# Last group's tensor-engine schedule: class-value matmuls redistributed, early share cut from 11 pairs to 5, and filler matmuls added before the first probability transpose

A Trainium2 kernel in raw Bass, reviewed for correctness before it was run.

## The reference

~~~python
import numpy as np
import jax
import jax.numpy as jnp
def _softmax(x, axis=-1):
    return jax.nn.softmax(x, axis=axis)
def _gelu(x):
    return jax.nn.gelu(x, approximate=True)
def _silu(x):
    return jax.nn.silu(x)
def _sigmoid(x):
    return jax.nn.sigmoid(x)
def _layernorm(x, axis=-1, eps=1e-05):
    m = jnp.mean(x, axis=axis, keepdims=True)
    v = jnp.var(x, axis=axis, keepdims=True)
    return (x - m) / jnp.sqrt(v + eps)
def _scatter_add(tgt, idx, src, axis=0):
    return tgt.at[idx].add(src)
def _segment_sum(src, seg, n):
    return jax.ops.segment_sum(src, seg, n)
kernel_name = 'mk_vit_tower_d1_tok_img512_r4_c966cf'
def setup_inputs(seed: int=0):
    np.random.seed(seed)
    _w = jnp.asarray
    def _rec_inputs():
        import jax
        import jax.numpy as jnp
        _rk = jax.random.key(seed)
        x = -0.000147625 + 0.999875 * jax.random.normal(jax.random.fold_in(_rk, 1), (64, 3, 224, 224), jnp.float32)
        return x
    x = _rec_inputs()
    def _L0_tok_setup():
        import jax, jax.numpy as jnp
        import numpy as np
        N_PATCHES = 8
        PATCH = 28
        C = 3
        IN_D = C * PATCH * PATCH
        HID = 128
        SEQ = N_PATCHES * N_PATCHES + 1
        def _positional_embedding(seq_len, dim):
            i = np.arange(seq_len)[:, None].astype(np.float32)
            j = np.arange(dim)[None, :].astype(np.float32)
            ang = i / np.power(100000.0, j / dim)
            pe = np.where(j % 2 == 0, np.sin(ang), np.cos(ang))
            return jnp.asarray(pe, dtype=jnp.float32)
        key = jax.random.key(seed)
        k1, k2, k3, k4 = jax.random.split(key, 4)
        B = 64
        X = jax.random.normal(k1, (B, C, 224, 224), dtype=jnp.float32)
        bound = 1.0 / np.sqrt(IN_D)
        W = jax.random.uniform(k2, (HID, IN_D), minval=-bound, maxval=bound, dtype=jnp.float32)
        b = jax.random.uniform(k3, (HID,), minval=-bound, maxval=bound, dtype=jnp.float32)
        class_token = jax.random.uniform(k4, (1, HID), dtype=jnp.float32)
        pos_embed = _positional_embedding(SEQ, HID)
        return {'X': X, 'W': W, 'b': b, 'class_token': class_token, 'pos_embed': pos_embed}
    _L0_tok_all = _L0_tok_setup()
    _L0_tok_in = {k: v for k, v in _L0_tok_all.items() if k in ('W', 'b', 'class_token', 'pos_embed')}
    del _L0_tok_all
    def _L0_attn_setup():
        import jax, jax.numpy as jnp
        import numpy as np
        D_MODEL = 128
        N_HEADS = 8
        D_HEAD = D_MODEL // N_HEADS
        EPS = 1e-06
        def _split_heads(t, B, S):
            return t.reshape(B, S, N_HEADS, D_HEAD).transpose(0, 2, 1, 3)
        def _reference_tuple_inner(x, Wq, bq, Wk, bk, Wv, bv, Wo, bo):
            B, S, _ = x.shape
            q = _split_heads(x @ Wq.T + bq, B, S)
            k = _split_heads(x @ Wk.T + bk, B, S)
            v = _split_heads(x @ Wv.T + bv, B, S)
            q = jax.nn.relu(q)
            k = jax.nn.relu(k)
            k_sum = k.sum(axis=-1, keepdims=True)
            attn = jnp.einsum('bhnd,bhmd->bhnm', q, k) / (k_sum + EPS)
            attn = jax.nn.softmax(attn, axis=-1)
            out = jnp.einsum('bhnm,bhmd->bhnd', attn, v)
            out = out.transpose(0, 2, 1, 3).reshape(B, S, D_MODEL)
            return (out @ Wo.T + bo, attn)
        key = jax.random.key(seed)
        ks = jax.random.split(key, 9)
        B, S = (2, 512)
        scale = 0.02
        x = jax.random.normal(ks[0], (B, S, D_MODEL), dtype=jnp.float32)
        Wq = jax.random.normal(ks[1], (D_MODEL, D_MODEL), dtype=jnp.float32) * scale
        Wk = jax.random.normal(ks[2], (D_MODEL, D_MODEL), dtype=jnp.float32) * scale
        Wv = jax.random.normal(ks[3], (D_MODEL, D_MODEL), dtype=jnp.float32) * scale
        Wo = jax.random.normal(ks[4], (D_MODEL, D_MODEL), dtype=jnp.float32) * scale
        bq = jax.random.normal(ks[5], (D_MODEL,), dtype=jnp.float32) * scale
        bk = jax.random.normal(ks[6], (D_MODEL,), dtype=jnp.float32) * scale
        bv = jax.random.normal(ks[7], (D_MODEL,), dtype=jnp.float32) * scale
        bo = jax.random.normal(ks[8], (D_MODEL,), dtype=jnp.float32) * scale
        return {'x': x, 'Wq': Wq, 'bq': bq, 'Wk': Wk, 'bk': bk, 'Wv': Wv, 'bv': bv, 'Wo': Wo, 'bo': bo}
    _L0_attn_all = _L0_attn_setup()
    _L0_attn_in = {k: v for k, v in _L0_attn_all.items() if k in ('Wq', 'bq', 'Wk', 'bk', 'Wv', 'bv', 'Wo', 'bo')}
    del _L0_attn_all
    def _L0_ffn_setup():
        import jax, jax.numpy as jnp
        import numpy as np
        B, T, C = (8, 256, 128)
        H = 256
        G, EG = (2, 4)
        E = G * EG
        K = 2
        LN_EPS = 1e-05
        def _swiglu(x):
            a, b = jnp.split(x, 2, axis=-1)
            return jax.nn.silu(a) * b
        key = jax.random.key(seed)
        ks = jax.random.split(key, 8)
        n = lambda k, shape, s: jax.random.normal(k, shape, dtype=jnp.float32) * s
        return {'x': n(ks[0], (B, T, C), 1.0), 'ln_scale': jnp.ones((C,), jnp.float32), 'ln_bias': jnp.zeros((C,), jnp.float32), 'shared_in_w': n(ks[1], (2 * H, C), 0.02), 'shared_out_w': n(ks[2], (C, H), 0.02), 'shared_out_b': jnp.zeros((C,), jnp.float32), 'expert_in_w': n(ks[3], (2 * H, C), 0.02), 'expert_out_weight': n(ks[4], (E, C, H), 0.02), 'expert_out_bias': jnp.zeros((E, C), jnp.float32), 'group_gate_w': n(ks[5], (G, C), 0.02), 'expert_gate_w': n(ks[6], (E, C), 0.02), 'group_bias': jnp.zeros((G,), jnp.float32), 'expert_bias': jnp.zeros((E,), jnp.float32)}
    _L0_ffn_all = _L0_ffn_setup()
    _L0_ffn_in = {k: v for k, v in _L0_ffn_all.items() if k in ('ln_scale', 'ln_bias', 'shared_in_w', 'shared_out_w', 'shared_out_b', 'expert_in_w', 'expert_out_weight', 'expert_out_bias', 'group_gate_w', 'expert_gate_w', 'group_bias', 'expert_bias')}
    del _L0_ffn_all
    return {'x': x, 'L0_tok_W': _L0_tok_in['W'], 'L0_tok_b': _L0_tok_in['b'], 'L0_tok_class_token': _L0_tok_in['class_token'], 'L0_tok_pos_embed': _L0_tok_in['pos_embed'], 'L0_attn_Wq': _L0_attn_in['Wq'], 'L0_attn_bq': _L0_attn_in['bq'], 'L0_attn_Wk': _L0_attn_in['Wk'], 'L0_attn_bk': _L0_attn_in['bk'], 'L0_attn_Wv': _L0_attn_in['Wv'], 'L0_attn_bv': _L0_attn_in['bv'], 'L0_attn_Wo': _L0_attn_in['Wo'], 'L0_attn_bo': _L0_attn_in['bo'], 'L0_ffn_ln_scale': _L0_ffn_in['ln_scale'], 'L0_ffn_ln_bias': _L0_ffn_in['ln_bias'], 'L0_ffn_shared_in_w': _L0_ffn_in['shared_in_w'], 'L0_ffn_shared_out_w': _L0_ffn_in['shared_out_w'], 'L0_ffn_shared_out_b': _L0_ffn_in['shared_out_b'], 'L0_ffn_expert_in_w': _L0_ffn_in['expert_in_w'], 'L0_ffn_expert_out_weight': _L0_ffn_in['expert_out_weight'], 'L0_ffn_expert_out_bias': _L0_ffn_in['expert_out_bias'], 'L0_ffn_group_gate_w': _L0_ffn_in['group_gate_w'], 'L0_ffn_expert_gate_w': _L0_ffn_in['expert_gate_w'], 'L0_ffn_group_bias': _L0_ffn_in['group_bias'], 'L0_ffn_expert_bias': _L0_ffn_in['expert_bias']}
def reference(x, L0_tok_W, L0_tok_b, L0_tok_class_token, L0_tok_pos_embed, L0_attn_Wq, L0_attn_bq, L0_attn_Wk, L0_attn_bk, L0_attn_Wv, L0_attn_bv, L0_attn_Wo, L0_attn_bo, L0_ffn_ln_scale, L0_ffn_ln_bias, L0_ffn_shared_in_w, L0_ffn_shared_out_w, L0_ffn_shared_out_b, L0_ffn_expert_in_w, L0_ffn_expert_out_weight, L0_ffn_expert_out_bias, L0_ffn_group_gate_w, L0_ffn_expert_gate_w, L0_ffn_group_bias, L0_ffn_expert_bias):
    import jax
    import jax.numpy as jnp
    def _L0_tok_ref(X, W, b, class_token, pos_embed):
        import jax, jax.numpy as jnp
        import numpy as np
        N_PATCHES = 8
        PATCH = 28
        C = 3
        IN_D = C * PATCH * PATCH
        HID = 128
        SEQ = N_PATCHES * N_PATCHES + 1
        def _positional_embedding(seq_len, dim):
            i = np.arange(seq_len)[:, None].astype(np.float32)
            j = np.arange(dim)[None, :].astype(np.float32)
            ang = i / np.power(100000.0, j / dim)
            pe = np.where(j % 2 == 0, np.sin(ang), np.cos(ang))
            return jnp.asarray(pe, dtype=jnp.float32)
        B = X.shape[0]
        patches = X.reshape(B, C, N_PATCHES, PATCH, N_PATCHES, PATCH)
        patches = patches.transpose(0, 2, 4, 1, 3, 5).reshape(B, N_PATCHES * N_PATCHES, IN_D)
        tokens = jnp.einsum('bpi,hi->bph', patches, W) + b
        cls = jnp.broadcast_to(class_token[None, :, :], (B, 1, HID))
        tokens = jnp.concatenate([cls, tokens], axis=1)
        return tokens * pos_embed[None, :, :]
    def _L0_attn_ref(x, Wq, bq, Wk, bk, Wv, bv, Wo, bo):
        import jax, jax.numpy as jnp
        import numpy as np
        D_MODEL = 128
        N_HEADS = 8
        D_HEAD = D_MODEL // N_HEADS
        EPS = 1e-06
        def _split_heads(t, B, S):
            return t.reshape(B, S, N_HEADS, D_HEAD).transpose(0, 2, 1, 3)
        def _reference_tuple_inner(x, Wq, bq, Wk, bk, Wv, bv, Wo, bo):
            B, S, _ = x.shape
            q = _split_heads(x @ Wq.T + bq, B, S)
            k = _split_heads(x @ Wk.T + bk, B, S)
            v = _split_heads(x @ Wv.T + bv, B, S)
            q = jax.nn.relu(q)
            k = jax.nn.relu(k)
            k_sum = k.sum(axis=-1, keepdims=True)
            attn = jnp.einsum('bhnd,bhmd->bhnm', q, k) / (k_sum + EPS)
            attn = jax.nn.softmax(attn, axis=-1)
            out = jnp.einsum('bhnm,bhmd->bhnd', attn, v)
            out = out.transpose(0, 2, 1, 3).reshape(B, S, D_MODEL)
            return (out @ Wo.T + bo, attn)
        return _reference_tuple_inner(x, Wq, bq, Wk, bk, Wv, bv, Wo, bo)[0]
    def _L0_ffn_ref(x, ln_scale, ln_bias, shared_in_w, shared_out_w, shared_out_b, expert_in_w, expert_out_weight, expert_out_bias, group_gate_w, expert_gate_w, group_bias, expert_bias):
        import jax, jax.numpy as jnp
        import numpy as np
        B, T, C = (8, 256, 128)
        H = 256
        G, EG = (2, 4)
        E = G * EG
        K = 2
        LN_EPS = 1e-05
        def _swiglu(x):
            a, b = jnp.split(x, 2, axis=-1)
            return jax.nn.silu(a) * b
        Bx, Tx, Cx = x.shape
        S = Bx * Tx
        flat = x.reshape(S, Cx)
        mu = flat.mean(-1, keepdims=True)
        var = ((flat - mu) ** 2).mean(-1, keepdims=True)
        flat = (flat - mu) * jax.lax.rsqrt(var + LN_EPS) * ln_scale + ln_bias
        h_shared = _swiglu(flat @ shared_in_w.T)
        out_shared = h_shared @ shared_out_w.T + shared_out_b
        g_logits = flat @ group_gate_w.T + group_bias
        g_idx = jnp.argmax(g_logits, axis=-1)
        e_logits = (flat @ expert_gate_w.T).reshape(S, G, EG)
        e_sel = jnp.take_along_axis(e_logits, g_idx[:, None, None], axis=1)[:, 0, :]
        e_sel = e_sel + expert_bias.reshape(G, EG)[g_idx]
        e_probs = jax.nn.softmax(e_sel, axis=-1)
        topv, topi = jax.lax.top_k(e_probs, K)
        topv = topv / (topv.sum(-1, keepdims=True) + 1e-08)
        disp = g_idx[:, None] * EG + topi
        h_expert = _swiglu(flat @ expert_in_w.T)
        rows = jnp.arange(S)[:, None]
        comb = jnp.zeros((S, E), flat.dtype).at[rows, disp].add(topv)
        cnt = jnp.zeros((S, E), flat.dtype).at[rows, disp].add(1.0)
        routed = cnt @ expert_out_bias
        for e in range(E):
            routed = routed + comb[:, e:e + 1] * (h_expert @ expert_out_weight[e].T)
        return (out_shared + routed).reshape(Bx, Tx, Cx)
    h = _L0_tok_ref(x, L0_tok_W, L0_tok_b, L0_tok_class_token, L0_tok_pos_embed)
    h = h + _L0_attn_ref(_layernorm(h, axis=-1), L0_attn_Wq, L0_attn_bq, L0_attn_Wk, L0_attn_bk, L0_attn_Wv, L0_attn_bv, L0_attn_Wo, L0_attn_bo)
    h = h + _L0_ffn_ref(_layernorm(h, axis=-1), L0_ffn_ln_scale, L0_ffn_ln_bias, L0_ffn_shared_in_w, L0_ffn_shared_out_w, L0_ffn_shared_out_b, L0_ffn_expert_in_w, L0_ffn_expert_out_weight, L0_ffn_expert_out_bias, L0_ffn_group_gate_w, L0_ffn_expert_gate_w, L0_ffn_group_bias, L0_ffn_expert_bias)
    return h
_drawn_inputs = setup_inputs
def setup_inputs(seed=0):
    import zlib
    import numpy as np
    out = dict(_drawn_inputs(seed))
    spreads = {'L0_ffn_ln_scale': (1.0, 0.2),
     'L0_ffn_ln_bias': (0.0, 0.1),
     'L0_ffn_shared_out_b': (0.0, 0.1),
     'L0_ffn_expert_out_bias': (0.0, 0.1),
     'L0_ffn_group_bias': (0.0, 0.1),
     'L0_ffn_expert_bias': (0.0, 0.1)}
    factors = {'L0_attn_Wq': 4.228,
     'L0_attn_bq': 7.216,
     'L0_attn_Wk': 3.932,
     'L0_attn_bk': 25.755,
     'L0_ffn_shared_in_w': 2.724,
     'L0_ffn_shared_out_w': 2.737,
     'L0_ffn_expert_in_w': 3.761,
     'L0_ffn_expert_out_weight': 3.749}
    for name, (base, spread) in spreads.items():
        noise = np.random.default_rng([zlib.crc32(name.encode()), seed]).standard_normal(out[name].shape)
        drawn = base * np.exp(spread * noise) if base else spread * noise
        out[name] = jnp.asarray(drawn.astype(out[name].dtype))
    for name, factor in factors.items():
        out[name] = (out[name] * factor).astype(out[name].dtype)
    return out
~~~

## The kernel before

This version passed the check below.

Parts that the change does not touch are left out, as marked.

~~~python
from contextlib import ExitStack
import numpy as np
import concourse.bass as bass
from concourse import mybir
F32 = mybir.dt.float32
F32R = mybir.dt.float32r
ALU = mybir.AluOpType
ACT = mybir.ActivationFunctionType
AX = mybir.AxisListType
IMAGES, CHANNELS, SIDE, GRID = 64, 3, 224, 8
PATCH = SIDE // GRID
NPATCH = GRID * GRID
SEQ = NPATCH + 1
D = 128
IN_D = CHANNELS * PATCH * PATCH
NMAIN = IN_D // 128
NTAIL = IN_D - NMAIN * 128
GROUP_IMAGES = 8
GROUPS = IMAGES // GROUP_IMAGES
TOK = GROUP_IMAGES * NPATCH
TILES = TOK // 128
HEADS, DH = 8, 16
HP = HEADS // 2
H = 256
HC = H // 128
EXPERTS, EG = 8, 4
NGATE = 2 + EXPERTS
BIAS_ROWS = 128
TAIL_ROWS = 64 + NTAIL
ATTN_EPS = 1e-6
LN_EPS = 1e-5
AHEAD = 6
EARLY = 11
PIECES = [(0, 1), (1, 3)] + [(j, j + 3) for j in range(3, NMAIN, 3)]
FIRST_FILL = {3: 0, 5: 3, 6: 4, 9: 6, 10: 7, 13: 9, 14: 10, 18: 12, NMAIN + 1: 13}
FILLS = {1: (2, 4, 2, 2, 2, 1, 2, 1, 1), 2: (2, 3, 2, 2, 2, 1, 2, 1), 3: (1, 5, 1, 2, 2, 1, 2, 1, 1),
         4: (1, 4, 2, 2, 2, 1, 2, 1, 1), 5: (1, 4, 2, 2, 2, 1, 2, 1, 1), 6: (1, 4, 2, 2, 2, 1, 2, 1)}
C_ID, C_PAR, C_TRI, C_THR, C_HROW, C_HMASK, C_PMASK = 0, 128, 130, 146, 150, 158, 286
C_HEAD, C_BIAS = 302, 310
NCONST = 312
V_POS, V_TOK_B, V_BK, V_BV, V_SCALE, V_BIAS = NCONST, NCONST + 64, NCONST + 65, NCONST + 66, NCONST + 67, NCONST + 68
NCOLS = NCONST + 69
def shape_constants():
    c = np.zeros((128, NCONST), np.float32)
    p = np.arange(128)
    c[:, C_ID:C_ID + 128] = np.eye(128)
    c[:, C_PAR:C_PAR + 2] = (p[:, None] // DH % 2) == np.arange(2)
    i, j = np.meshgrid(np.arange(EG), np.arange(EG), indexing="ij")
    c[:, C_TRI:C_TRI + 16] = (j < i).reshape(1, 16)
    c[:, C_THR:C_THR + EG] = np.arange(EG)[None] - 1
    c[:, C_HROW:C_HROW + 8] = (p[:, None] % 8) == np.arange(8)
    c[:, C_HMASK:C_HMASK + 128] = (p[:, None] % 8) == (np.arange(128)[None] // DH)
    c[:, C_PMASK:C_PMASK + 16] = (p[:, None] // 8) == np.arange(16)
    c[:, C_HEAD:C_HEAD + HEADS] = (p[:, None] // DH) == np.arange(HEADS)
    c[:, C_BIAS] = np.where(p <= EXPERTS, 1, -1)
    c[:, C_BIAS + 1] = p > EXPERTS
    return c
class Event:
    def __init__(self, ctx, nc, name, per=1):
        self.sem = ctx.enter_context(nc.semaphore(name))
        self.per = per
def need(engine, event, g, k=None):
    value = event.per * g + (event.per if k is None else k)
    if isinstance(value, int) and value <= 0:
        return
    engine.wait_ge(event.sem, value)
def vit_tower(nc, A, out):
    ctx = ExitStack()
    with ctx:
        def sb(name, shape, dt=F32):
            return ctx.enter_context(nc.sbuf_tensor(name, shape, dt))
        def ps(name, shape):
            return ctx.enter_context(nc.psum_tensor(name, shape, F32))
        def ev(name, per=1):
            return Event(ctx, nc, name, per)
        const = sb("const", [128, NCOLS])
        w_patch = sb("w_patch", [128, NMAIN, D])
        w_patch_tail = sb("w_patch_tail", [TAIL_ROWS, D])
        w_tail = sb("w_tail", [TAIL_ROWS, D], F32R)
        bq_row = sb("bq_row", [128, D])
        w_in_lo = sb("w_in_lo", [128, 2, 2 * H], F32R)
        w_in_hi = sb("w_in_hi", [128, 2, 2 * H], F32R)
        w_gate = sb("w_gate", [128, NGATE])
        gate_b = sb("gate_b", [128, NGATE])
        w_sout = sb("w_sout", [128, HC, D])
        w_eout_lo = sb("w_eout_lo", [128, HC, EXPERTS, D], F32R)
        w_eout_hi = sb("w_eout_hi", [128, HC, EXPERTS, D], F32R)
        out_bias = sb("out_bias", [BIAS_ROWS, D])
        bias_s = sb("bias_s", [BIAS_ROWS, D], F32R)
        bias_hi = sb("bias_hi", [BIAS_ROWS, D], F32R)
        bias_own = sb("bias_own", [BIAS_ROWS, 2, D])
        w_attn = sb("w_attn", [128, 4, D])
        wq, wk, wv, wo = (w_attn[:, i, :] for i in range(4))
        ident = const[:, C_ID:C_ID + 128]
        pos_t = const[:, V_POS:V_POS + NPATCH]
        tok_b, bk_col, bv_col, ln_scale, ln_bias = (const[:, v:v + 1] for v in (V_TOK_B, V_BK, V_BV, V_SCALE, V_BIAS))
        x_main = sb("x_main", [128, NMAIN, TOK])
        x_tail = sb("x_tail", [TAIL_ROWS, TOK])
        x_tail_hi = sb("x_tail_hi", [TAIL_ROWS, TOK], F32R)
        x_tail_lo = sb("x_tail_lo", [TAIL_ROWS, TOK], F32R)
        h_t = [sb(f"h_t{i}", [128, TOK]) for i in range(2)]
        h_nat = [sb(f"h_nat{i}", [128, TOK]) for i in range(2)]
        stats1 = sb("stats1", [128, TILES, 6])
        mv1 = sb("mv1", [128, 6, TILES])
        var1 = sb("var1", [128, TILES])
        rstd1 = sb("rstd1", [128, TILES])
        neg_half = sb("neg_half", [128, TILES])
        hn_nat = sb("hn_nat", [128, TOK])
        hn_t = sb("hn_t", [128, TOK])
        q_mask = sb("q_mask", [128, GROUP_IMAGES, 2, NPATCH])
        k_t = sb("k_t", [128, TOK])
        k_sel = sb("k_sel", [128, 2 * HEADS])
        q_sum_eps = sb("q_sum_eps", [128, TILES, HEADS])
        q_rec = sb("q_rec", [128, TILES, HEADS])
        q_nat = sb("q_nat", [128, TOK])
        k_bd = sb("k_bd", [128, GROUP_IMAGES, HP, SEQ])
        v_bd = sb("v_bd", [128, IMAGES // 2, 2, HP, 32])
        shift = [sb(f"shift{i}", [128, HP, 2, SEQ]) for i in range(2)]
# ... lines 119 to 184 left out
        tc_soft = [sb("tc_soft", [128, 2, NPATCH]), x_main[:, 8, 0:2 * NPATCH].rearrange("p (a m) -> p a m", m=NPATCH)]
        tc_val = x_main[:, 8, 256:256 + EARLY * HEADS]
        tc_cc = sb("tc_cc", [128, 4])
        tc_cc_exp = sb("tc_cc_exp", [128, 4])
# ... lines 189 to 208 left out
        scores = ps("scores", [128, 2, 512])
        B0 = ps("B0", [128, 512])
        B1 = ps("B1", [128, 512])
        O = ps("O", [128, 512])
        C = ps("C", [128, 2, 512])
# ... lines 214 to 228 left out
        qt_full, q_done = ev("qt_full"), ev("q_done", 2)
        v_full, v_done = ev("v_full"), ev("v_done", 2)
        s_full, max_done, sub_done = ev("s_full", TILES), ev("max_done", TILES), ev("sub_done", TILES)
        exp_done, psum_done = ev("exp_done", 2 * TILES), ev("psum_done", TILES)
# ... lines 233 to 263 left out
        POOL_INIT = 4
# ... lines 265 to 272 left out
        FIRST, ROW, FFN = 16 * len(first_loads), 16 * len(row_loads), 16 * len(ffn_loads)
# ... lines 274 to 285 left out
        def prob_bank(p):
            return (B0, B1)[p % 2]
        def is_class(g):
            return isinstance(g, int) and g == GROUPS
        def ffn_banks(g, k):
# ... lines 291 to 293 left out
            if g == GROUPS - 1:
                return (B0, B1) if k % 2 == 0 else (acc, O)
            return (C0, C1) if k % 2 == 0 else (scores[:, 0, :], scores[:, 1, :])
        def z_sides(g):
# ... lines 298 to 314 left out
        def count_bank(g):
            return B0[:, 128:256] if is_class(g) else B1 if g == GROUPS - 1 else B0
        def shared_bank(g):
            return B0[:, 384:512] if is_class(g) else B0 if g == GROUPS - 1 else C0
        def shared_t_bank(g):
            return B0[:, 256:384] if is_class(g) else B0 if g == GROUPS - 1 else C0
        ysh_t = hn_t
        def expert_bank(u):
# ... lines 323 to 371 left out
        def _(pe):
            mm = nc.tensor.matmul
            def transposes(dst, tiles, rows=128):
                for t, src in enumerate(tiles):
                    last = nc.tensor.transpose(dst[0:rows, t * 128:(t + 1) * 128], src, ident)
                return last
            def patch(g, j0, j1):
                if j0 == 0:
                    need(pe, hT_done, g - 1)
                for j in range(j0, j1):
# ... lines 382 to 386 left out
                    if j < NMAIN:
                        last = mm(acc[:, :], w_patch[:, j, :], x_main[:, j, :], start=(j == 0), stop=False)
                        if any(j == b - 1 for _, b in PIECES):
                            last.then_inc(x_used.sem, 1)
                    else:
                        need(pe, xtlo_done, g)
                        mm(acc[:, :], w_tail[:, :], x_tail_hi[:, :], start=False, stop=False)
                        mm(acc[:, :], w_tail[:, :], x_tail_lo[:, :], start=False, stop=True)\
                            .then_inc(acc_full.sem, 1)
            def to_natural(g, par):
# ... lines 397 to 403 left out
            def k_proj(g):
                need(pe, hnt_done, g)
                if not is_int(g, 1):
                    need(pe, zt_done, g - 1)
                mm(B1[:, :], wk[:, :], hn_t[:, :], start=True, stop=True).then_inc(k_full.sem, 1)
            def q_proj(g):
                need(pe, h2_done, g - 1)
                for t in range(TILES):
                    last = mm(B0[:, t * D:(t + 1) * D], hn_t[:, t * 128:(t + 1) * 128], wq[:, :], start=True, stop=True)
                last.then_inc(q_full.sem, 1)
            def k_sums(g):
                need(pe, kt_done, g)
                need(pe, o1_done, g - 1)
                for t in range(TILES):
                    last = mm(O[:, t * 16:(t + 1) * 16], k_t[:, t * 128:(t + 1) * 128], k_sel[:, :], start=True, stop=True)
                last.then_inc(ks_full.sem, 1)
            def v_proj(g):
                need(pe, qraw_done, g)
                for t in range(TILES):
                    last = mm(B0[:, t * D:(t + 1) * D], hn_t[:, t * 128:(t + 1) * 128], wv[:, :], start=True, stop=True)
                last.then_inc(v_full.sem, 1)
            def q_transpose(g):
# ... lines 426 to 428 left out
            def score(g, p):
# ... lines 430 to 435 left out
                for b2 in range(2):
                    b = 2 * p + b2
                    for half in range(2):
                        r, pairs = slice(64 * half, 64 * half + 64), slice(2 * half, 2 * half + 2)
                        dst = score_banks(p)[:, half, 0:HP * SEQ].rearrange("p (h b m) -> p h b m", h=2, b=2)[:, :, b2, :]
                        last = mm(dst, q_mask[r, b, :, :].rearrange("p e n -> p (e n)"),
                                  k_bd[r, b, pairs, :].rearrange("p h m -> p (h m)"), start=True, stop=True)
                last.then_inc(s_full.sem, 1)
            def prob_transpose(g, p):
                need(pe, exp_done, g, 2 * p + 2)
                dst = prob_bank(p)
                if p == 0:
                    need(pe, v_done, g)
                elif p == 1:
                    need(pe, q_done, g)
# ... lines 451 to 453 left out
            def prob_v(g, p):
                need(pe, pt_done, g, p + 1)
                if p == 0:
                    need(pe, v_done, g)
                    need(pe, cscore_done, g)
                    if g == GROUPS - 2:
# ... lines 460 to 464 left out
                for hp in range(HP):
                    c = (p % 2) * 256 + hp * 64
                    pair = v_bd[:, bass.ds(g * TILES + p, 1), :, hp, :].rearrange("p a b c -> p (a b) c")
                    last = mm(O[:, c:c + 64].rearrange("p (b c) -> p b c", b=2), probs_t[p % 2][:, hp * 128:(hp + 1) * 128], pair,
                              start=True, stop=True)
                last.then_inc(pv_full.sem, 1)
            def attn_transpose(g):
# ... lines 472 to 475 left out
            def out_proj(g):
# ... lines 477 to 479 left out
                for t in range(TILES):
                    last = mm(B0[:, t * D:(t + 1) * D], attn_t[:, t * 128:(t + 1) * 128], wo[:, :],
                              start=True, stop=True)
                last.then_inc(y_full.sem, 1)
            def z_transpose(g):
# ... lines 485 to 488 left out
            def gates(g, tiles, rows):
# ... lines 490 to 495 left out
                for t in range(tiles):
                    last = mm(gate_bank(g)[0:rows, t * NGATE:(t + 1) * NGATE], plain[:, t * 128:t * 128 + rows], w_gate[:, :],
                              start=True, stop=True)
                last.then_inc(g_full.sem, 1)
            def ffn_in(g, k, n):
# ... lines 501 to 517 left out
                for bank, first, full in ((a_bank, c * 128, ina_full), (b_bank, H + c * 128, inb_full)):
                    cols = slice(first, first + 128)
                    mm(bank[:, 0:n], w_in_hi[:, net, cols], hi[:, 0:n], start=True, stop=False)
                    mm(bank[:, 0:n], w_in_hi[:, net, cols], lo[:, 0:n], start=False, stop=False)
                    mm(bank[:, 0:n], w_in_lo[:, net, cols], hi[:, 0:n], start=False, stop=True)\
                        .then_inc(full.sem, 1)
            def counts(g, tiles, rows):
# ... lines 525 to 531 left out
                for t in range(tiles):
                    last = nc.tensor.transpose(count_bank(g)[0:BIAS_ROWS, t * 128:t * 128 + rows], count[0:rows, t, :],
                                               ident[0:rows, 0:rows])
                last.then_inc(cnt_full.sem, 1)
            def shared_t(g, n, parts=(0, 1)):
                dst = shared_t_bank(g)[:, 0:n]
                if 0 in parts:
                    need(pe, hid_done, g)
                    if is_class(g):
                        need(pe, cnt_done, g)
                    elif g == GROUPS - 1:
                        need(pe, h2_done, GROUPS)
                    else:
                        need(pe, sub_done, g + 1)
                    mm(dst, w_sout[:, 0, :], hidden_of(g)[:, 0, 0:n], start=True, stop=False)
                if 1 in parts:
                    need(pe, cnt_done, g)
                    mm(dst, w_sout[:, 1, :], hidden_of(g)[:, 1, 0:n], start=False, stop=False)
                    mm(dst, bias_s[:, :], count_t[:, 0:n], start=False, stop=True).then_inc(sht_full.sem, 1)
            def shared_natural(g, tiles, rows):
                need(pe, sht_done, g)
                for t in range(tiles):
                    last = nc.tensor.transpose(shared_bank(g)[0:rows, t * D:(t + 1) * D], ysh_t[:, t * 128:t * 128 + rows],
                                               ident)
                last.then_inc(sh_full.sem, 1)
            def expert(g, u, rows):
                t, half = u // 2, u % 2
                if u == 0:
                    need(pe, hlo_done, g)
                if is_class(g):
                    need(pe, hid_done, g)
                elif u >= 4:
                    need(pe, prod_done, g, u - 3)
                elif g == GROUPS - 1:
                    need(pe, prod_done, g - 1, u + 5)
                elif u == 0:
                    need(pe, sub_done, g + 1)
                    if g < GROUPS - 2:
                        need(pe, nat_done, g + 2)
                elif u == 3:
                    need(pe, ysh_done, g)
                dst = (acc, O)[u] if is_class(g) else expert_bank(u)
                cols = slice(t * 128, t * 128 + rows)
                side_hi, side_lo = hidden_sides(g)
                for c in range(HC):
                    w_hi, w_lo = (w[:, c, half * EG:(half + 1) * EG, :].rearrange("p e d -> p (e d)")
                                  for w in (w_eout_hi, w_eout_lo))
                    h_hi, h_lo = side_hi[:, c, cols], side_lo[:, c, cols]
                    mm(dst[0:rows, :], h_hi, w_hi, start=(c == 0), stop=False)
                    mm(dst[0:rows, :], h_hi, w_lo, start=False, stop=False)
                    last = mm(dst[0:rows, :], h_lo, w_hi, start=False, stop=(c == HC - 1))
                last.then_inc((ecls_full if is_class(g) else e_full).sem, 1)
            def class_columns():
                pe.wait_ge(cdve.sem, 9)
                nc.tensor.transpose(C0[:, 0:128], k_cls[:, :], ident)
                nc.tensor.transpose(C0[:, 128:256], qn_cls[:, :], ident).then_inc(cpe.sem, 1)
            def class_scores(half):
                need(pe, cscore_done, GROUPS - 2 + half)
                if half:
                    need(pe, hT_done, GROUPS - 1)
                    pe.wait_ge(tpr_done.sem, 1)
                nc.tensor.transpose(class_score_bank(half), cls_scores[:, half * 128:(half + 1) * 128], ident)\
                    .then_inc(tsc_full.sem, 1)
            def class_probs(half):
                pe.wait_ge(tsum_step.sem, 6 * half + 6)
                need(pe, hT_done, GROUPS - 1)
                nc.tensor.transpose(acc[:, 256 + half * 128:256 + (half + 1) * 128],
                                    tc_soft[half].rearrange("p a m -> p (a m)"), ident).then_inc(tpr_full.sem, 1)
            def class_values(first, end):
                need(pe, tpr_done, 1 if end > IMAGES // 4 else 0)
                if first >= EARLY:
                    need(pe, o1_done, GROUPS - 1)
                else:
                    pe.wait_ge(tmax_step.sem, 8)
                for pair in range(first, end):
                    for b2, bank, col in ((0, acc, pair * HEADS), (1, O, pair * HEADS + (128 if pair < EARLY else 0))):
                        r = slice(64 * b2, 64 * b2 + 64)
                        last = mm(bank[:, col:col + HEADS], v_bd[r, pair, b2, :, :].rearrange("p h c -> p (h c)"),
                                  tc_prob_t[r, pair * HEADS:(pair + 1) * HEADS], start=True, stop=True)
                if end == EARLY:
                    last.then_inc(tval_full.sem, 1)
                elif end == IMAGES // 2:
                    pe.wait_ge(cdve.sem, 20)
                    mm(O[:, 256:256 + IMAGES], v_cls_rows[:, :], tc_pcc_bd[:, :, :, :].rearrange("p a b c -> p (a b c)"),
                       start=True, stop=True).then_inc(tval_full.sem, 1)
            def class_out():
                pe.wait_ge(town_step.sem, 5)
                need(pe, hid_done, GROUPS - 1, 3)
                mm(B0[0:IMAGES, 0:D], tc_attn_t[:, :], wo[:, :], start=True, stop=True).then_inc(tout_full.sem, 1)
            def class_sum():
                pe.wait_ge(prodcls_done.sem, 2)
                need(pe, ysh_done, GROUPS)
                for e in range(EXPERTS):
                    last = mm(B0[0:IMAGES, 0:D], ident[0:IMAGES, 0:IMAGES],
                              prod_cls[0:IMAGES, e // EG, (e % EG) * D:(e % EG + 1) * D],
                              start=(e == 0), stop=(e == EXPERTS - 1))
                last.then_inc(clssum_full.sem, 1)
            def class_z_transpose():
                need(pe, z_done, GROUPS, 1)
                need(pe, cnt_done, GROUPS - 1)
                nc.tensor.transpose(B1[:, 0:IMAGES], z_cls[0:IMAGES, :], ident[0:IMAGES, 0:IMAGES]).then_inc(zt_full.sem, 1)
            patch(0, 0, NMAIN)
            pe.wait_ge(wt_done.sem, 2)
            patch(0, NMAIN, NMAIN + 1)
            to_natural(0, 0)
            patch(1, 0, 3)
            pe.wait_ge(w_row.sem, ROW)
            pe.wait_ge(hcls_step.sem, 4)
            nc.tensor.transpose(B1[:, 0:128], hn_cls[:, :], ident).then_inc(cpe.sem, 1)
            patch(1, 3, 4)
            pe.wait_ge(cact.sem, 1)
            mm(O[:, 0:128], hn_cls_t[:, :], wq[:, :], start=True, stop=True)
            mm(O[:, 128:256], hn_cls_t[:, :], wk[:, :], start=True, stop=True)
            mm(O[:, 256:384], hn_cls_t[:, :], wv[:, :], start=True, stop=True)
            mm(O[:, 384:512], bv_col[:, 0:1].to_broadcast([128, 128]), wo[:, :], start=True, stop=True)\
                .then_inc(cpe.sem, 1)
            normed_t(0)
            patch(1, 4, AHEAD)
            def attention_opening(g, par, fill):
                fill(3, 5)
                prob_transpose(g, 0)
                fill(5, 6)
                prob_v(g, 0)
                score(g, 2)
                fill(6, 9)
                score(g, 3)
                prob_transpose(g, 1)
                fill(9, 10)
                prob_v(g, 1)
                fill(10, 13)
                prob_transpose(g, 2)
                fill(13, 14)
                prob_v(g, 2)
                fill(14, 18)
                prob_transpose(g, 3)
                fill(18, NMAIN + 1)
                prob_v(g, 3)
                to_natural(g + 1, 1 - par)
            def attention_filled(g, par):
                fill_next(g, 1)
                prob_transpose(g, 0)
                score(g, 2)
                score(g, 3)
                fill_next(g, 2)
                prob_transpose(g, 1)
                fill_next(g, 3)
                prob_v(g, 0)
                prob_v(g, 1)
                fill_next(g, 4)
                prob_transpose(g, 2)
                fill_next(g, 5)
                prob_transpose(g, 3)
                counts(g - 1, TILES, 128)
                shared_t(g - 1, TOK, (0,))
                fill_next(g, 6)
                prob_v(g, 2)
                fill_next(g, 7)
                prob_v(g, 3)
                to_natural(g + 1, 1 - par)
                shared_t(g - 1, TOK, (1,))
                expert(g - 1, 0, 128)
                shared_natural(g - 1, TILES, 128)
                fill_next(g, 8)
            def fill_next(g, k):
                first = sum(sum(FILLS[b]) for b in range(1, g)) + sum(FILLS[g][:k])
                for n in range(max(first, 1), first + sum(FILLS[g][k:k + 1])):
                    p, j = divmod(n, NMAIN + 1)
                    patch(3 + p, j, j + 1)
            def body(g, par):
                last = has_last(g)
                def fill(j0, j1):
                    if j1 <= 3:
                        patch(1, AHEAD + 8 + 2 * j0 - (j0 > 0), AHEAD + 9 + 4 * (j1 > 1))
                    else:
                        a, b = FIRST_FILL[j0], FIRST_FILL[j1]
                        patch(2, a, b)
                def fill_first(j0, j1):
                    if not last:
                        patch(2, j0, j1)
                k_proj(g)
                if not last:
                    patch(1, AHEAD, AHEAD + 2)
                if last and not is_int(g, 1):
                    gates(g - 1, TILES, 128)
                if not last:
                    class_columns()
                    patch(1, AHEAD + 2, AHEAD + 4)
                q_proj(g)
                if not last:
                    patch(1, AHEAD + 4, AHEAD + 6)
                if last:
                    k_sums(g)
                if is_int(g, 1):
                    z_transpose(0)
                v_proj(g)
                if not last:
                    pe.wait_ge(cdve.sem, 12)
                    k_sums(g)
                    patch(1, AHEAD + 6, AHEAD + 8)
                if is_int(g, 1):
                    patch(3, 0, 1)
                    gates(0, TILES, 128)
                    pe.wait_ge(wlo_done.sem, 6)
                if last:
                    ffn_in(g - 1, 0, TOK)
                    ffn_in(g - 1, 1, TOK)
                if g == GROUPS - 2:
                    class_scores(0)
                q_transpose(g)
                if last:
                    ffn_in(g - 1, 2, TOK)
                    ffn_in(g - 1, 3, TOK)
                if not last:
                    fill(0, 1)
                else:
                    fill_next(g, 0)
                score(g, 0)
                if not last:
                    fill(1, 3)
                score(g, 1)
                if last:
                    attention_filled(g, par)
                else:
                    attention_opening(g, par, fill)
                fill_first(13, 15)
                attn_transpose(g)
                if last:
                    expert(g - 1, 1, 128)
                fill_first(15, 16)
                out_proj(g)
                if last:
                    expert(g - 1, 2, 128)
                fill_first(16, 18)
                normed_t(g + 1)
                if not last:
                    fill_first(18, NMAIN + 1)
                if last:
                    expert(g - 1, 3, 128)
                    expert(g - 1, 4, 128)
                    expert(g - 1, 5, 128)
                    z_transpose(g)
                    expert(g - 1, 6, 128)
                    expert(g - 1, 7, 128)
                if g == GROUPS - 2:
                    class_probs(0)
            groups(body)
            L = GROUPS - 1
            k_proj(L)
            gates(L - 1, TILES, 128)
            q_proj(L)
            k_sums(L)
            v_proj(L)
            ffn_in(L - 1, 0, TOK)
            ffn_in(L - 1, 1, TOK)
            class_scores(1)
            q_transpose(L)
            ffn_in(L - 1, 2, TOK)
            ffn_in(L - 1, 3, TOK)
            class_values(0, 5)
            score(L, 0)
            score(L, 1)
            class_values(5, EARLY)
            prob_transpose(L, 0)
            score(L, 2)
            score(L, 3)
            prob_transpose(L, 1)
            prob_v(L, 0)
            prob_v(L, 1)
            prob_transpose(L, 2)
            shared_t(L - 1, TOK, (0,))
            prob_transpose(L, 3)
            counts(L - 1, TILES, 128)
            prob_v(L, 2)
            prob_v(L, 3)
            shared_t(L - 1, TOK, (1,))
            expert(L - 1, 0, 128)
            class_values(EARLY, 14)
            attn_transpose(L)
            shared_natural(L - 1, TILES, 128)
            class_values(14, 16)
            out_proj(L)
            class_probs(1)
            expert(L - 1, 1, 128)
            class_values(16, 22)
            expert(L - 1, 2, 128)
            class_values(22, 28)
            z_transpose(L)
            expert(L - 1, 3, 128)
            class_values(28, IMAGES // 2)
            ffn_in(L, 0, TOK)
            expert(L - 1, 4, 128)
            gates(L, TILES, 128)
            expert(L - 1, 5, 128)
            ffn_in(L, 1, TOK)
            expert(L - 1, 6, 128)
            ffn_in(L, 2, TOK)
            expert(L - 1, 7, 128)
            class_out()
            ffn_in(L, 3, TOK)
            counts(L, TILES, 128)
            shared_t(L, TOK, (0,))
            shared_t(L, TOK, (1,))
            expert(L, 0, 128)
            class_z_transpose()
            expert(L, 1, 128)
            gates(GROUPS, 1, IMAGES)
            ffn_in(GROUPS, 0, IMAGES)
            ffn_in(GROUPS, 1, IMAGES)
            shared_natural(L, TILES, 128)
            expert(L, 2, 128)
            ffn_in(GROUPS, 2, IMAGES)
            ffn_in(GROUPS, 3, IMAGES)
            expert(L, 3, 128)
            counts(GROUPS, 1, IMAGES)
            expert(L, 4, 128)
            expert(L, 5, 128)
            shared_t(GROUPS, IMAGES)
            expert(GROUPS, 0, IMAGES)
            expert(GROUPS, 1, IMAGES)
            shared_natural(GROUPS, 1, IMAGES)
            expert(L, 6, 128)
            expert(L, 7, 128)
            class_sum()
        @block.scalar
        def _(act):
            def go(dst, src, func=ACT.Copy, **kw):
                return nc.scalar.activation(dst, src, func, **kw)
            def load_table(g, k, func):
                need(act, table_done, g, k)
                go(table_row[:, :], const[:, 0:1], func).then_inc(table_done.sem, 1)
            def natural(g, par):
                need(act, nat_full, g)
                need(act, h2_done, g - 2)
                go(h_nat[par][:, :], C1[:, :]).then_inc(nat_done.sem, 1)
            def normed_t(g):
                need(act, hnt_full, g)
                go(hn_t[:, :], B1[:, :]).then_inc(hnt_done.sem, 1)
            def k_plain(g):
                need(act, k_full, g)
                go(k_t[:, :], B1[:, :], ACT.Relu, bias=bk_col[:, 0:1]).then_inc(kt_done.sem, 1)
            def q_masked(g):
                need(act, qt_full, g)
                for e in range(2):
                    go(q_mask[:, :, e, :], B1[:, :].rearrange("p (b n) -> p b n", n=NPATCH),
                       scale=const[:, C_PAR + e:C_PAR + e + 1]).then_inc(q_done.sem, 1)
            def v_blocks(g):
                need(act, v_full, g)
                for b2 in range(2):
                    r = slice(64 * b2, 64 * b2 + 64)
                    go(v_bd[r, bass.ds(g * TILES, TILES), b2, :, :], B0[r, :].rearrange("p (a h c) -> p a h c", h=HP, c=32))\
                        .then_inc(v_done.sem, 1)
            def k_blocks(g):
                need(act, k_full, g)
                for hp in range(HP):
                    r = slice(32 * hp, 32 * hp + 32)
                    go(k_bd[r, :, hp, 0:NPATCH], B1[r, :].rearrange("p (b m) -> p b m", m=NPATCH), ACT.Relu,
                       bias=bk_col[r, 0:1])\
                        .then_inc(kbd_done.sem, 1)
            def exps(g, p):
                need(act, sub_done, g, p + 1)
                need(act, pt_full, *((g, p - 1) if p >= 2 else (g - 1, p + 3)))
                need(act, psum_done, *((g, p - 1) if p >= 2 else (g - 1, p + 3)))
                need(act, pcls_done, g - 1, p // 2 + 1)
                go(probs[p % 2][:, :, :].rearrange("p h (b m) -> p h b m", b=2),
                   shift[p % 2][:, :, :, 0:NPATCH], ACT.Exp).then_inc(exp_done.sem, 1)
                go(exp_cls[:, p], shift[p % 2][:, :, :, NPATCH], ACT.Exp)\
                    .then_inc(exp_done.sem, 1)
            def tail_high(g):
                need(act, x_in[-1], g)
                need(act, acc_full, g - 1)
                go(x_tail_hi[:, :], x_tail[:, :]).then_inc(xthi_done.sem, 1)
            def probs_out(g, p):
                need(act, pt_full, g, p + 1)
                if p >= 2:
# ... lines 906 to 960 left out
            def weights_high():
                act.wait_ge(w_ffn.sem, FFN)
                for i in range(2):
                    go(w_in_hi[:, i], w_in_raw[i][:, :]).then_inc(whi_done.sem, 1)
                for c in range(HC):
                    go(w_eout_hi[:, c].rearrange("p e d -> p (e d)"), w_eout_raw[c].rearrange("p a b -> p (a b)"))\
# ... lines 967 to 987 left out
            def class_values_out():
                act.wait_ge(tval_full.sem, 1)
                go(tc_val[:, :], O[:, 128:128 + EARLY * HEADS]).then_inc(tval_done.sem, 1)
            def attention_filled(g, par, last):
                probs_out(g, 0)
# ... lines 993 to 1045 left out
            L = GROUPS - 1
# ... lines 1047 to 1095 left out
        def _(dve):
# ... lines 1097 to 1132 left out
            def q_add(g):
                need(dve, q_full, g)
                need(dve, qt_full, g - 1)
                v.tensor_tensor(q_nat[:, :].rearrange("p (t d) -> p t d", d=D),
                                B0[:, :].rearrange("p (t d) -> p t d", d=D),
                                bq_row[:, :].unsqueeze(1).to_broadcast([128, TILES, D]), ALU.add)\
                    .then_inc(qraw_done.sem, 1)
# ... lines 1140 to 1197 left out
            def residual(g, par):
                need(dve, y_full, g)
                need(dve, hbo_done, g)
                v.tensor_tensor(h2[par][:, :], B0[:, :], h_nat[par][:, :], ALU.add).then_inc(h2_done.sem, 1)
            def norm2(g, src, tiles, rows):
                need(dve, h2_done, g)
# ... lines 1204 to 1341 left out
            def class_output():
                need(dve, ysh_done, GROUPS)
                need(dve, clssum_full, 0)
                v.tensor_tensor(y_cls[0:IMAGES, :], y_cls[0:IMAGES, :], B0[0:IMAGES, 0:D], ALU.add)\
                    .then_inc(ycls_done.sem, 1)
            dve.wait_ge(w_first.sem, FIRST)
# ... lines 1348 to 1430 left out
            def class_own():
                dve.wait_ge(tval_full.sem, 2)
                dve.wait_ge(tval_done.sem, 1)
                first = EARLY * HEADS
                for b2, src, a, b in ((0, acc[:, 0:256], 0, IMAGES // 2), (1, tc_val, 0, EARLY),
                                      (1, O[:, first:256], EARLY, IMAGES // 2)):
                    v.tensor_tensor(tc_own[:, b2, a:b], src.rearrange("p (a h) -> p a h", h=HEADS),
                                    const[:, C_HEAD:C_HEAD + HEADS].unsqueeze(1).to_broadcast([128, b - a, HEADS]),
# ... lines 1439 to 1444 left out
            def class_residual():
                dve.wait_ge(tout_full.sem, 1)
                v.tensor_tensor(h2_cls[0:IMAGES, :], B0[0:IMAGES, 0:D], h_cls_bo[0:IMAGES, :], ALU.add)\
                    .then_inc(h2_done.sem, 1)
            def attention_filled(g, par, last):
# ... lines 1450 to 1520 left out
            L = GROUPS - 1
# ... lines 1522 to 1591 left out
        def _(pool):
# ... lines 1593 to 1618 left out
            def weights_low():
                for i in range(2):
                    pool.wait_ge(whi_done.sem, i + 1)
                    q.tensor_tensor(w_in_lo[:, i], w_in_raw[i][:, :], w_in_hi[:, i].bitcast(F32), ALU.subtract)\
                        .then_inc(wlo_done.sem, 1)
                for c in range(HC):
# ... lines 1625 to 1707 left out
            L = GROUPS - 1
# ... lines 1709 to 1731 left out
OUT_SHAPE = (IMAGES, SEQ, D)
def kernel(x, L0_tok_W, L0_tok_b, L0_tok_class_token, L0_tok_pos_embed, L0_attn_Wq, L0_attn_bq, L0_attn_Wk,
# ... lines 1734 to 1772 left out
    for name, a in layouts.items():
        a = np.ascontiguousarray(a)
        arrays[f"in_{name}"] = a
        A[name] = nc.dram_tensor(f"in_{name}", a.shape, mybir.dt.from_np(a.dtype), kind="ExternalInput").ap()
    out = nc.dram_tensor("out_tokens", OUT_SHAPE, F32, kind="ExternalOutput").ap()
# ... lines 1778 to 1781 left out
~~~

## The change

The change reshapes the tensor engine's stream for the last image group. Only five pairs of class-value products are now computed early and saved through `tc_val`. The remaining pairs move into later gaps around the attention transpose, the output projection and the expert matmuls. Where the second early batch stood, seven matmuls into the idle bank `B0`, whose results nobody reads, keep the array busy until the first softmax tile is ready.

~~~diff
--- before.py
+++ after.py
@@ -29,9 +29,9 @@
 TAIL_ROWS = 64 + NTAIL
 ATTN_EPS = 1e-6
 LN_EPS = 1e-5
 AHEAD = 6
-EARLY = 11
+EARLY = 5
 PIECES = [(0, 1), (1, 3)] + [(j, j + 3) for j in range(3, NMAIN, 3)]
 FIRST_FILL = {3: 0, 5: 3, 6: 4, 9: 6, 10: 7, 13: 9, 14: 10, 18: 12, NMAIN + 1: 13}
 FILLS = {1: (2, 4, 2, 2, 2, 1, 2, 1, 1), 2: (2, 3, 2, 2, 2, 1, 2, 1), 3: (1, 5, 1, 2, 2, 1, 2, 1, 1),
          4: (1, 4, 2, 2, 2, 1, 2, 1, 1), 5: (1, 4, 2, 2, 2, 1, 2, 1, 1), 6: (1, 4, 2, 2, 2, 1, 2, 1)}
@@ -613,8 +613,12 @@
                 elif end == IMAGES // 2:
                     pe.wait_ge(cdve.sem, 20)
                     mm(O[:, 256:256 + IMAGES], v_cls_rows[:, :], tc_pcc_bd[:, :, :, :].rearrange("p a b c -> p (a b c)"),
                        start=True, stop=True).then_inc(tval_full.sem, 1)
+            def unread(n):
+                need(pe, v_done, GROUPS - 1)
+                for _ in range(n):
+                    mm(B0[:, :], w_in_hi[:, 0, 0:128], w_in_hi[:, 0, 0:512], start=True, stop=True)
             def class_out():
                 pe.wait_ge(town_step.sem, 5)
                 need(pe, hid_done, GROUPS - 1, 3)
                 mm(B0[0:IMAGES, 0:D], tc_attn_t[:, :], wo[:, :], start=True, stop=True).then_inc(tout_full.sem, 1)
@@ -786,12 +790,12 @@
             class_scores(1)
             q_transpose(L)
             ffn_in(L - 1, 2, TOK)
             ffn_in(L - 1, 3, TOK)
-            class_values(0, 5)
+            class_values(0, EARLY)
             score(L, 0)
             score(L, 1)
-            class_values(5, EARLY)
+            unread(7)
             prob_transpose(L, 0)
             score(L, 2)
             score(L, 3)
             prob_transpose(L, 1)
@@ -804,21 +808,21 @@
             prob_v(L, 2)
             prob_v(L, 3)
             shared_t(L - 1, TOK, (1,))
             expert(L - 1, 0, 128)
-            class_values(EARLY, 14)
+            class_values(EARLY, 8)
             attn_transpose(L)
             shared_natural(L - 1, TILES, 128)
-            class_values(14, 16)
+            class_values(8, 10)
             out_proj(L)
             class_probs(1)
             expert(L - 1, 1, 128)
+            class_values(10, 16)
+            expert(L - 1, 2, 128)
             class_values(16, 22)
-            expert(L - 1, 2, 128)
-            class_values(22, 28)
             z_transpose(L)
             expert(L - 1, 3, 128)
-            class_values(28, IMAGES // 2)
+            class_values(22, IMAGES // 2)
             ffn_in(L, 0, TOK)
             expert(L - 1, 4, 128)
             gates(L, TILES, 128)
             expert(L - 1, 5, 128)
~~~

## The check

The check is the build for the chip, then a run in the instruction-level simulator with its race detector on. The run must end, and the outputs must be finite and agree with the reference within bounds. The ways it can end:

A. it passes
B. a data race: two accesses to the same memory (SBUF, PSUM or DRAM) that nothing orders, a PSUM bank conflict among them
C. a semaphore race: a wait that different increments can meet, or an increment or clear that is not ordered with a wait and can change what the wait sees
D. deadlock or hang: instructions wait on each other for ever, whether the build finds the cycle, the simulator stops, or the run times out
E. NaN or inf turns up in an output or on the way
F. wrong values: finite, but they differ from the reference by more than the check allows
G. a read of memory that was never written or still holds another tile's data, or an access out of bounds
H. the build refuses the kernel: no space, an operand or instruction that the hardware rules do not allow, or a check of the builder such as low-precision accumulation
I. the chip stops the program with an error

## The review, before the run

**`EARLY = 5`, columns and shapes.**
- `class_values(0, EARLY)` writes `acc[:, 0:40]` and `O[:, 128:168]`. It then meets `end == EARLY` and raises `tval_full` once.
- The scalar engine copies `O[:, 128:128 + EARLY * HEADS]`, 40 columns, into `tc_val`, which is also 40 wide.
- In `class_own`, `first` is 40, so `O[:, 40:256]` is 216 columns, or 27 pairs for `EARLY..32`.
- The pieces (0,5), (5,8), (8,10), (10,16), (16,22), (22,32) cover every pair once. No piece straddles `EARLY`.
- `tval_full` still reaches 2: once at `end == EARLY`, once at `end == IMAGES // 2`. Safe.

**`unread(7)` into `B0`.**
- The last data in `B0` is from `v_proj(L)`. Its reader is `v_blocks`, and `need(pe, v_done, GROUPS - 1)` waits for 2·7+2 = 16, which is both halves.
- The next writer is `prob_transpose(L, 0)` on the same engine, with the same wait. It rewrites all 512 columns before anyone reads.
- `ffn_in(L-1, …)` uses C0, C1 and `scores`, so no accumulation group is open in `B0`.
- The operands are F32R weights. They were complete before `pe.wait_ge(wlo_done.sem, 6)` in group 1. The slice `0:512` fits `2 * H`.
- The wait adds no cycle, because `prob_transpose(L, 0)` already required it at that point.

**`O` after attention.** Every piece from pair 5 on waits `need(pe, o1_done, GROUPS - 1)`, as the later pieces did before. Columns 40–87 are now also written in this phase, into a bank whose attention readers have finished. Safe.

**`acc`, the doubtful place.**
- This one bank holds class values in columns 0–255 and both probability transposes in columns 256–511. `class_probs(1)` writes `acc[:, 384:512]` and raises `tpr_full`. A vector or scalar instruction then reads those columns and raises `tpr_done` to 2.
- The guard in `class_values` is `need(pe, tpr_done, 1 if end > IMAGES // 4 else 0)`. That means `tpr_done >= 2` only when `end > 16`, and `>= 1` otherwise.
- In the old order every piece with `end <= 16` came before `class_probs(1)`. Every piece after it had `end` of 22, 28 or 32 and so waited for 2. The second transpose's reader had therefore left `acc` before the tensor engine wrote there again.
- The new order is `class_probs(1)`, `expert(L - 1, 1, 128)`, `class_values(10, 16)`. Here `end` is 16, so the wait is only `tpr_done >= 1`, which was met long before.
- `expert` with `g = GROUPS - 2, u = 1` takes none of its wait branches. The `o1_done` wait concerns an earlier event.
- So nothing orders the matmuls into `acc[:, 80:128]` after the read of `acc[:, 384:512]`.

The columns are disjoint and the operands correct, since pairs 10–15 use the first half of `tc_prob_t`. The bank and partitions are shared, however. The Trainium skill's PSUM page says a tensor-engine write and another engine's read in one bank and quadrant collide even at different columns.

The kernel elsewhere waits for exactly this reason. `shared_t` for the class rows waits `cnt_done` before its first matmul, although that matmul writes `B0[:, 256:320]` and the counts lie in `B0[:, 128:192]`. `class_sum` waits `ysh_done` although it writes `B0[0:IMAGES, 0:D]` and the reader is at 384–511. The old code kept banks exclusive, and this piece does not.

The one escape is a detector that reports only accesses overlapping in simulated time. The six matmuls of `expert(L - 1, 1)` leave the reader some time, but that is not an order.

**Deadlock.** `class_values(16, 22)` needs `tpr_done >= 2`, and the transpose that its producer reads, `class_probs(1)`, is earlier in the same stream. No new wait depends on later tensor work.

**Numerics.** The products are the same, each with `start=True, stop=True`, so no accumulation bits matter.

Least trust: `class_values(10, 16)` placed after `class_probs(1)`.

A 0.20, B 0.71, C 0.01, D 0.02, E 0.01, F 0.02, G 0.01, H 0.01, I 0.01

Forecast: B

## The result

The version failed with a data race.

~~~text
PsumBankConflict: PSUM bank conflict (core 0): Activation READ(acc) and the earlier PE WRITE(acc) both use PSUM bank 0, partitions 0-31, and nothing orders them: the earlier instruction is PE instruction #1454 and engine Activation is only synchronized with PE instructions through #1441. Two engines may not access one 2048-byte PSUM bank within the same 32-partition quadrant at the same time, reads included and whether or not their bytes overlap (here partitions 0-127 on PE and 0-127 on Activation): the bank is one single-ported RAM per partition and the hardware does not arbitrate. On trn2 the NEFF runs to completion and NRT reports TRAINIUM_NC_ERROR_TYPE_PSUM_COLLISION (NRT_EXEC_COMPLETED_WITH_ERR, code 1004), a colliding read can return corrupted data and a colliding Activation or DVE write is mostly dropped; measured for every pairing of a PE write, an Activation read or write and a DVE read or write in one block, clean across quadrants and across banks. Order the two with a semaphore wait, or put them on different banks. (neuron-cc's scheduler fences such pairs, in a pass concourse does not run; Tile serializes the accesses to each PSUM bank.)
Prior Instruction I-2262 :  PE Matmult out=[dt.float32@acc_set+104:[[512, 128], [1, 8]]] in=[dt.float32@tc_prob_t_set+104:[[256, 64], [1, 8]], dt.float32@v_bd_set+3328:[[8192, 64], [1, 128]]] start_tensor_calc=True stop_tensor_calc=True tile_size=(64, 128) tile_position=(0, 0) 
Current Instruction I-3238 : ACT Activation wait:S[tpr_full]>=2 out=[dt.float32@tc_prob_t_set+128:[[256, 128], [1, 128]]] in=[dt.float32@acc_set+384:[[512, 128], [1, 128]], 0, 1, 0] func=ActivationFunctionType.Copy  update:S[tpr_done]++1
~~~

## The repair

A later version passed the same check. Against the failing version:

~~~diff
--- before.py
+++ after.py
@@ -810,21 +810,21 @@
             shared_t(L - 1, TOK, (1,))
             expert(L - 1, 0, 128)
             class_values(EARLY, 8)
             attn_transpose(L)
             shared_natural(L - 1, TILES, 128)
             class_values(8, 10)
             out_proj(L)
             class_probs(1)
             expert(L - 1, 1, 128)
-            class_values(10, 16)
+            class_values(10, 17)
             expert(L - 1, 2, 128)
-            class_values(16, 22)
+            class_values(17, 22)
             z_transpose(L)
             expert(L - 1, 3, 128)
             class_values(22, IMAGES // 2)
             ffn_in(L, 0, TOK)
             expert(L - 1, 4, 128)
             gates(L, TILES, 128)
             expert(L - 1, 5, 128)
             ffn_in(L, 1, TOK)
             expert(L - 1, 6, 128)
~~~

## Why

**The lines.** One bank, `acc`, holds two things late in the last group. `class_probs(1)` transposes into `acc[:, 384:512]` and raises `tpr_full`. `class_values` writes eight columns per pair into `acc`, starting at `pair * HEADS`. The only wait in `class_values` that concerns the reader of those transposes is `need(pe, tpr_done, 1 if end > IMAGES // 4 else 0)`. With one increment per step it means `tpr_done >= 2` when `end > 16`, and `tpr_done >= 1` otherwise.

Before the change, the pieces with `end` up to 16 all stood before `class_probs(1)`. The pieces after it had `end` 22, 28 and 32, so they waited for 2. The change put `class_values(10, 16)` after `class_probs(1)` and `expert(L - 1, 1, 128)`. Its `end` is 16, so of `tpr_done` it waits only for the first increment. `expert(L - 1, 1, 128)` is called with `g = GROUPS - 2` and `u = 1`, which reaches none of the waits in `expert`. The tensor engine is therefore free to write `acc` while the scalar engine still has to read it.

**The message, counted out.** The current instruction is the scalar engine's copy. It waits `S[tpr_full]>=2`, reads `acc_set+384`, writes `tc_prob_t_set+128` and increments `tpr_done`. The earlier instruction writes eight columns at `acc_set+104`. Since 104 = 13 · 8, it is pair 13, and its operand `v_bd_set+3328` agrees, as 3328 = 13 · 256.

The numbers fit too. If #1441 is the transpose of `class_probs(1)`, the six matmuls of `expert(L - 1, 1, 128)` are #1442 to #1447. Pairs 10, 11 and 12 take two matmuls each, #1448 to #1453. The `acc` matmul of pair 13 is then #1454, as reported. The scalar engine's knowledge of the tensor engine ends at the transpose. The matmuls of the piece come after it and do not wait for the copy. The columns 104–111 and 384–511 are disjoint, but the bank and the partitions are shared, and the checker forbids that where nothing orders the two accesses.

**The repair.** `class_values(10, 17)` is the line that cures it. Its `end` of 17 exceeds 16, so the piece begins with `tpr_done >= 2`. The copy raises that value on completion, so every matmul of the piece comes after the read. Pair 16 needs this wait for its data anyway: it reads `tc_prob_t` from column 128, which that copy writes. Pairs 10–15 need it only for the bank, and they get it because the wait stands ahead of the loop.

`class_values(17, 22)` only keeps the pairs complete. Its `end` is 22, and its wait is the same as before.

This is a real order, not a silenced check. It still rests on where the pieces are cut, because the guard is written in terms of `end` and says nothing of the bank.

**What has nothing to do with it.** `EARLY = 5`, `unread(7)`, `class_values(EARLY, 8)` and `class_values(8, 10)` are all in the version that passed. The last two stand before `class_probs(1)`. The copy's wait on the transpose therefore orders them ahead of the read.

**Not settled.** The `acc` writes of pairs 10, 11 and 12 are just as unordered, and the message does not say why pair 13 is the one named. No timing is shown, so neither the overlap on a device nor the cost of the added wait is known.

## On a chip

It can do harm on a chip when the copy and one of these matmuls overlap in time. The Trainium skill's PSUM page says a tensor-engine write and a scalar-engine read in one bank and quadrant are not arbitrated even at disjoint columns, that the run ends with status 1004, and that colliding reads mostly return wrong data, which here would enter the second half of `tc_prob_t`. Whether the two overlap in a given run is not shown; nothing in the code prevents it.

## The review in hindsight

The review named the fault, its place and its letter. The step that decided it was to evaluate the guard for the new piece in its new position: "Here `end` is 16, so the wait is only `tpr_done >= 1`, which was met long before." It had first shown why the old order was safe, namely that every piece after `class_probs(1)` had an `end` above 16. It then checked that `expert(L - 1, 1, 128)` supplies no wait of its own.

It also did not stop at disjoint columns, and took the bank as the unit. The escape it left open, a detector that reports only accesses overlapping in time, did not apply: the message complains that "nothing orders them". The review could not name the reading engine because those lines are left out above; the message shows it is the scalar engine. There is no real flaw in the argument.

## What to carry to other kernels

When a schedule is rearranged, evaluate every conditional wait again with the new arguments at the new place. A guard chosen by an argument such as `end > IMAGES // 4` may have protected a bank only because of where the calls stood. For each PSUM bank that holds several things, list the reads and writes of every engine, and ask for an order between any two on different engines that share a 32-partition quadrant, even where the columns are disjoint.
